# A change to a kernel

A Trainium2 kernel in Tile for eight cores. Each change is traced through the code before it is run; then its result is given, and at the end why.

## The inputs

From the reference program:

~~~python
kernel_name = 'mk_rec_standalone_d1_rec_r8_242de6'
_drawn_inputs = setup_float32
def setup_float32(seed: int=0):
    np.random.seed(seed)
    _w = jnp.asarray
    def _rec_inputs():
        import jax
        import jax.numpy as jnp
        _rk = jax.random.key(0)
        r_x = -0.000718957 + 1.00057 * jax.random.normal(jax.random.fold_in(_rk, 1), (512, 40, 32), jnp.float32)
        return r_x
    r_x = _rec_inputs()
    def _L0_rec_setup():
        import jax, jax.numpy as jnp
        import numpy as np
        B, F0, D = (256, 40, 32)
        LAYER0, LAYER1 = (128, 128)
        key = jax.random.key(0)
        k1, k2, k3 = jax.random.split(key, 3)
        x = jax.random.normal(k1, (B, F0, D), dtype=jnp.float32)
        W0 = jax.random.normal(k2, (F0, F0, LAYER0), dtype=jnp.float32) * 0.05
        b0 = jnp.zeros((LAYER0,), dtype=jnp.float32)
        W1 = jax.random.normal(k3, (F0, LAYER0 // 2, LAYER1), dtype=jnp.float32) * 0.05
        b1 = jnp.zeros((LAYER1,), dtype=jnp.float32)
        return {'x': x, 'W0': W0, 'b0': b0, 'W1': W1, 'b1': b1}
    _L0_rec_all = _L0_rec_setup()
    _L0_rec_in = {k: v for k, v in _L0_rec_all.items() if k in ('W0', 'b0', 'W1', 'b1')}
    del _L0_rec_all
    return {'r_x': r_x, 'L0_rec_W0': _L0_rec_in['W0'], 'L0_rec_b0': _L0_rec_in['b0'], 'L0_rec_W1': _L0_rec_in['W1'], 'L0_rec_b1': _L0_rec_in['b1']}
def setup_float32(seed=0):
    import zlib
    import numpy as np
    out = dict(_drawn_inputs(seed))
    spreads = {'L0_rec_b0': (0.0, 0.312), 'L0_rec_b1': (0.0, 0.1)}
    factors = {}
    for name, (base, spread) in spreads.items():
        noise = np.random.default_rng([zlib.crc32(name.encode()), seed]).standard_normal(out[name].shape)
        drawn = base * np.exp(spread * noise) if base else spread * noise
        out[name] = jnp.asarray(drawn.astype(out[name].dtype))
    for name, factor in factors.items():
        out[name] = (out[name] * factor).astype(out[name].dtype)
    return out
def setup_inputs():
    return {k: jnp.asarray(v).astype(jnp.bfloat16) for k, v in setup_float32(0).items()}
~~~

## The kernel

This version passes the check below.

~~~python
from contextlib import ExitStack
import numpy as np
import ml_dtypes
from concourse import bass, mybir
BF = mybir.dt.bfloat16
F32 = mybir.dt.float32
ACTF = mybir.ActivationFunctionType
ALU = mybir.AluOpType
AX = mybir.AxisListType
F, D, R = 40, 32, 128
NB = 64
CHUNKS = [8, 8, 16, 16, 8, 8]
STARTS = [sum(CHUNKS[:c]) for c in range(len(CHUNKS))]
BY_PE = 3
NT = 7
KR = 120
GD = (1, 8, 15)
GN = (7, 7, 6)
def input_shard_spec():
    return {"r_x": (("core_a", "core_b", "hbm"), None, None)}
def _pairs():
    rows = {}
    for g in range(3):
        for t in range(GN[g]):
            for p in range(39):
                rows[t, 40 * g + p] = divmod(41 * p + GD[g] + t, 40)
    for i in range(F):
        rows[6, 80 + i] = (i, i)
    assert len({frozenset(r) for r in rows.values()}) == 820
    return rows
def _consts():
    sel = np.zeros((104, 4, 128), np.float32)
    cd = np.zeros((128, NT, 56), np.float32)
    for (t, p), (i, j) in _pairs().items():
        base = 64 * (t % 2)
        sel[base + i, t // 2, p] = 1.0
        sel[base + j, t // 2, p] = 1.0
        if i == j:
            cd[p, t, 16 + i] = 2.0
        else:
            cd[p, t, 16 + i] = -1.0
            cd[p, t, 16 + j] = -1.0
    for p in range(64, 80):
        cd[p, 6, p - 64] = 1.0
    selh = np.zeros((64, 4, 128), np.float32)
    for p in range(128):
        for J in range(4):
            selh[4 * (p % 16) + J, J, p] = 1.0
    ident = np.eye(128, dtype=np.float32)
    bf = ml_dtypes.bfloat16
    return (sel.astype(bf).reshape(104, -1),
            np.concatenate([cd.reshape(128, -1), ident], 1).astype(bf),
            selh.astype(bf).reshape(64, -1))
def _ap(t, offset, dims):
    return bass.AP(tensor=t.tensor, offset=t.offset + offset, ap=[list(d) for d in dims])
def kernel(tc, ins, outs):
    nc = tc.nc
    x, w0, b0, w1, b1 = (ins[k][:] for k in ("r_x", "L0_rec_W0", "L0_rec_b0", "L0_rec_W1", "L0_rec_b1"))
    w0_rows = w0.rearrange("i j s -> (i j) s")
    out = outs[0][:, :].rearrange("(r p) f -> p r f", r=8)
    c_sel, c_rest, c_selh = _consts()
    d_sel = nc.inline_tensor(c_sel, name="c_sel")
    d_rest = nc.inline_tensor(c_rest, name="c_rest")
    d_selh = nc.inline_tensor(c_selh, name="c_selh")
    NC = len(CHUNKS)
    ncol = [nb * D for nb in CHUNKS]
    colsl = [slice(s * D, (s + nb) * D) for s, nb in zip(STARTS, CHUNKS)]
    bsl = [slice(s, s + nb) for s, nb in zip(STARTS, CHUNKS)]
    rw = lambda r: r * R
    LO = 1386
    SCR = 2360 - LO
    with (
        tc.sbuf_pool(name="const", bufs=1) as cp,
        tc.sbuf_pool(name="work", bufs=2) as wp,
        tc.tile_pool(name="scr", bufs=1, space=bass.MemoryType.DRAM) as dp,
        tc.psum_pool(name="ps_a", bufs=2) as pa,
        tc.psum_pool(name="ps_b", bufs=1) as pb,
        tc.psum_pool(name="ps_c", bufs=2) as pc,
        ExitStack() as late,
    ):
        xd = [dp.tile([F, n], BF, name=f"xd{c}") for c, n in enumerate(ncol)]
        hd = [dp.tile([64, n], BF, name=f"hd{c}") for c, n in enumerate(ncol)]
        wd = dp.tile([SCR, R], BF, name="wd")
        sel = cp.tile([104, 4, 128], BF, name="sel")
        rest = cp.tile([128, NT * 56 + 128], BF, name="rest")
        cd = rest[:, 0:NT * 56].rearrange("p (t m) -> p t m", t=NT)
        ident = rest[:, NT * 56:]
        selh = cp.tile([64, 4, 128], BF, name="selh")
        xt = [cp.tile([104, n], BF, name=f"xt{c}") for c, n in enumerate((*ncol[:3], sum(ncol[3:])))]
        wn = cp.tile([KR, NT, 128], BF, name="wn")
        wt = cp.tile([KR, NT, 128], BF, name="wt")
        v = cp.tile([KR, NT, 128], BF, name="v")
        w1s = [cp.tile([128, 4, 128], BF, name=f"w1s{i}") for i in range(5)]
        bias_b = cp.tile([128, 2], BF, name="bias_b")
        bias = cp.tile([128, 2], F32, name="bias")
        xa = [cp.tile([128, 5, n], BF, name=f"xa{c}") for c, n in enumerate(ncol)]
        ysum0 = cp.tile([128, NB], BF, name="ysum0")
        ysum1 = cp.tile([128, NB], BF, name="ysum1")
        junk = cp.tile([128, 512], BF, name="junk")
        def xcols(c):
            return (xt[c], slice(0, ncol[c])) if c < 3 else (xt[3], slice(colsl[c].start - colsl[3].start, colsl[c].stop - colsl[3].start))
        late.enter_context(tc.manual_schedule())
        def load_x(e, t, b_lo, nb, part):
            e.dma_start(out=xt[t][part:part + F, :].rearrange("p (b d) -> p b d", d=D),
                        in_=_ap(x, b_lo * F * D, [[D, F], [F * D, nb], [1, D]]))
        def load_xd(e, c):
            e.dma_start(out=xd[c][:].rearrange("i (b d) -> i b d", d=D),
                        in_=_ap(x, STARTS[c] * F * D, [[D, F], [F * D, CHUNKS[c]], [1, D]]))
        def load_xa(e, c):
            e.dma_start(out=xa[c][:].rearrange("p i n -> p (i n)"),
                        in_=xd[c][:].rearrange("(a i) n -> a (i n)", i=5)[:, None, :].to_broadcast([8, 16, 5 * ncol[c]]))
        def upper(e, g):
            e.dma_start(out=wn[40 * g:40 * g + 39, 0:GN[g], :].rearrange("p t s -> p (t s)"),
                        in_=_ap(w0, rw(GD[g]), [[rw(41), 39], [1, rw(GN[g])]]))
        def lower(e, g):
            n = 40 - GD[g] - GN[g] + 1
            e.dma_start(out=wt[40 * g:40 * g + n, 0:GN[g], :],
                        in_=_ap(w0, rw(40 * GD[g]), [[rw(41), n], [rw(40), GN[g]], [1, R]]))
        def lower_wrapped(e, g):
            n = 40 - GD[g] - GN[g] + 1
            e.dma_start(out=wt[40 * g + n:40 * g + 39, 0:GN[g], :],
                        in_=_ap(wd[:], rw(40 * GD[g] + 41 * n - LO), [[rw(41), 39 - n], [rw(40), GN[g]], [1, R]]))
        def load_w1(e, i):
            e.dma_start(out=w1s[i][:].rearrange("p j s -> p (j s)"),
                        in_=_ap(w1, rw(64 * i), [[rw(320), 8], [rw(4), 16], [1, 4 * R]]))
        sp_, ac, po = nc.sync, nc.scalar, nc.gpsimd
        nc.vector.memset(wn[:], 0.0)
        nc.vector.memset(wt[:], 0.0)
        nc.vector.memset(junk[:], 0.0)
        sp_.dma_start(out=wd[1599 - LO:SCR, :], in_=w0_rows[0:SCR - 1599 + LO, :])
        ac.dma_start(out=wd[0:1599 - LO, :], in_=w0_rows[LO:1599, :])
        load_x(sp_, 0, 0, CHUNKS[0], 0)
        ac.dma_start(out=sel[:].rearrange("p t m -> p (t m)"), in_=d_sel[:, :])
        load_x(sp_, 0, 0, CHUNKS[0], 64)
        ac.dma_start(out=rest[:], in_=d_rest[:, :])
        upper(po, 0)
        upper(po, 1)
        upper(po, 2)
        po.dma_start(out=wn[80:120, 6, :], in_=_ap(w0, 0, [[rw(41), 40], [1, R]]))
        lower(sp_, 0)
        lower(po, 1)
        lower(po, 2)
        lower_wrapped(sp_, 0)
        lower_wrapped(sp_, 1)
        lower_wrapped(sp_, 2)
        load_xd(po, 0)
        load_x(sp_, 1, STARTS[1], CHUNKS[1], 0)
        load_x(sp_, 1, STARTS[1], CHUNKS[1], 64)
        sp_.dma_start(out=selh[:].rearrange("p j m -> p (j m)"), in_=d_selh[:, :])
        with nc.allow_non_contiguous_dma(reason="biases"):
            po.dma_start(out=bias_b[:, 0:1], in_=_ap(b0, 0, [[1, 128], [1, 1]]))
        load_xa(sp_, 0)
        load_w1(po, 0)
        load_x(sp_, 2, STARTS[2], CHUNKS[2], 0)
        load_x(sp_, 2, STARTS[2], CHUNKS[2], 64)
        load_w1(sp_, 1)
        load_xd(po, 1)
        load_w1(sp_, 2)
        load_w1(po, 3)
        load_w1(sp_, 4)
        load_xd(po, 2)
        load_xa(sp_, 1)
        with nc.allow_non_contiguous_dma(reason="biases"):
            po.dma_start(out=bias_b[:, 1:2], in_=_ap(b1, 0, [[1, 128], [1, 1]]))
        load_x(sp_, 3, STARTS[3], NB - STARTS[3], 0)
        load_x(sp_, 3, STARTS[3], NB - STARTS[3], 64)
        for c in range(3, NC):
            load_xd(po, c)
        for c in range(2, NC):
            load_xa(po, c)
        z, r0, h0, h1, hr, sps = {}, {}, {}, {}, {}, {}
        def sums(c, half_):
            if half_ == 0:
                z[c] = wp.tile([128, NT, ncol[c]], BF, name="z")
            xs, cs = xcols(c)
            for t in range(4 * half_, min(4 * half_ + 4, NT)):
                if t % 2 == 0:
                    sps[c, t // 2] = pa.tile([128, 2, 512], F32, name="sp", tag="sp")
                base = 64 * (t % 2)
                nc.tensor.matmul(sps[c, t // 2][:, t % 2, :ncol[c]], lhsT=sel[base:base + F, t // 2, :],
                                 rhs=xs[base:base + F, cs], start=True, stop=True)
        def squares(c, k):
            m = min(2, NT - 2 * k)
            nc.scalar.activation(z[c][:, 2 * k:2 * k + m, :], sps[c, k][:, 0:m, :ncol[c]], ACTF.Square)
        def layer0(c):
            h0[c] = pb.tile([128, 512], F32, name="h0", tag="h0")
            for t in range(NT):
                nc.tensor.matmul(h0[c][:, :ncol[c]], lhsT=v[:, t, :], rhs=z[c][0:KR, t, :], start=t == 0, stop=t == NT - 1)
        def relu0(c):
            r0[c] = wp.tile([128, ncol[c]], BF, name="r0")
            nc.scalar.activation(r0[c][:], h0[c][:, :ncol[c]], ACTF.Relu, bias=bias[:, 0:1], scale=0.5)
        def spread_mm(c):
            hr[c] = wp.tile([128, 4, ncol[c]], BF, name="hr", bufs=3)
            n = ncol[c]
            for k in range(2):
                if c == 0:
                    ps = pc.tile([128, 2, n], F32, name="sph", tag="h1")[:]
                elif n <= 256:
                    if k == 0:
                        both = pa.tile([128, 4, 256], F32, name="sp", tag="sp")
                    ps = both[:, 2 * k:2 * k + 2, :n]
                else:
                    ps = pa.tile([128, 2, 512], F32, name="sp", tag="sp")[:, :, :n]
                sps[c, "h", k] = ps
                for q in range(2):
                    nc.tensor.matmul(ps[:, q, :], lhsT=selh[:, 2 * k + q, :], rhs=r0[c][0:64, :], start=True, stop=True)
        def spread_cp(c, k, e):
            (e.copy if e is nc.scalar else e.tensor_copy)(hr[c][:, 2 * k:2 * k + 2, :], sps[c, "h", k])
        def spread_dma(c):
            hr[c] = wp.tile([128, 4, ncol[c]], BF, name="hr", bufs=3)
            nc.sync.dma_start(out=hd[c][:], in_=r0[c][0:64, :])
            nc.sync.dma_start(out=hr[c][:].rearrange("p j n -> p (j n)"),
                              in_=hd[c][:].rearrange("(b j) n -> b (j n)", j=4)[None, :, :].to_broadcast([8, 16, 4 * ncol[c]]))
        def reduce_d(dst, src):
            with nc.allow_low_precision("sums are accumulated in fp32 and rounded once"):
                nc.vector.tensor_reduce(dst, src.rearrange("p (b d) -> p b d", d=D), axis=AX.X, op=ALU.add)
        def red0(c):
            reduce_d(ysum0[64:128, bsl[c]], r0[c][64:128, :])
        def layer1(c, i):
            if i == 0:
                h1[c] = pc.tile([128, 512], F32, name="h1", tag="h1")
            n = ncol[c]
            z1 = wp.tile([128, 4, n], BF, name="z1", bufs=6)
            nc.vector.tensor_mul(z1[:], hr[c][:], xa[c][:, i, None, :].to_broadcast([128, 4, n]))
            for J in range(4):
                nc.tensor.matmul(h1[c][:, :n], lhsT=w1s[i][:, J, :], rhs=z1[:, J, :], start=(i, J) == (0, 0), stop=(i, J) == (4, 3))
        def relu1(c):
            r0[c, 1] = wp.tile([128, ncol[c]], BF, name="r1")
            nc.scalar.activation(r0[c, 1][:], h1[c][:, :ncol[c]], ACTF.Relu, bias=bias[:, 1:2])
        def red1(c):
            reduce_d(ysum1[:, bsl[c]], r0[c, 1][:])
        def send(lo, hi, k):
            n = hi - lo
            yp = pb.tile([n, 192], F32, name="yp", tag="misc")
            nc.tensor.matmul(yp[:, 0:64], lhsT=ysum0[64:128, lo:hi], rhs=ident[64:128, 64:128], start=True, stop=True)
            nc.tensor.matmul(yp[:, 64:192], lhsT=ysum1[:, lo:hi], rhs=ident[:, :], start=True, stop=True)
            nc.vector.tensor_copy(mine[k][:], yp[:])
            cc.remote_dma_broadcast_einops(every[k][:], mine[k][:], remote_sem=cc.sems[k], repeat="R p f -> S p R f")
        def store(lo, hi, k):
            cc.wait_inc(cc.sems[k], 16, acquire=[every[k][:]])
            nc.sync.dma_start(out=out[lo:hi], in_=every[k][:])
        warm = pb.tile([128, 512], F32, name="warm", tag="h0")
        def keep_warm(k):
            for _ in range(k):
                nc.tensor.matmul(warm[:], lhsT=junk[:, 0:128], rhs=junk[:], start=True, stop=True)
        keep_warm(6)
        dps = pb.tile([128, 128], F32, name="dps", tag="misc")
        nc.scalar.activation(junk[:, 0:1], junk[:, 1:2], ACTF.Square)
        sums(0, 0)
        squares(0, 0)
        squares(0, 1)
        keep_warm(2)
        sums(0, 1)
        keep_warm(2)
        squares(0, 2)
        squares(0, 3)
        nc.vector.tensor_add(v[:], wn[:], wt[:])
        nc.vector.tensor_copy(bias[:, 0:1], bias_b[:, 0:1])
        for t in range(NT):
            nc.tensor.matmul(dps[64:120, :], lhsT=cd[0:KR, t, :], rhs=v[:, t, :], start=t == 0, stop=t == NT - 1)
        nc.vector.tensor_copy(v[64:120, 6, :], dps[64:120, :])
        sums(1, 0)
        squares(1, 0)
        squares(1, 1)
        layer0(0)
        relu0(0)
        sums(1, 1)
        squares(1, 2)
        squares(1, 3)
        spread_mm(0)
        spread_cp(0, 0, nc.vector)
        spread_cp(0, 1, nc.scalar)
        layer0(1)
        relu0(1)
        for c in range(NC):
            if c == 2:
                last = STARTS[NC - 1]
                every = [cp.tile([n, 8, 192], BF, name=f"every{n}") for n in (last, NB - last)]
                mine = [cp.tile([n, 192], BF, name=f"mine{n}") for n in (last, NB - last)]
                cc = late.enter_context(tc.collective(
                    replica_groups=[list(range(8))], shared_outs=[e[:] for e in every], sems=2))
            ahead = c + 2 < NC
            if c == 0:
                layer1(0, 0)
                spread_mm(1)
                spread_cp(1, 0, nc.scalar)
                spread_cp(1, 1, nc.scalar)
            if ahead:
                sums(c + 2, 0)
                squares(c + 2, 0)
                squares(c + 2, 1)
            if c:
                layer1(c, 0)
            layer1(c, 1)
            red0(c)
            if ahead and c:
                sums(c + 2, 1)
                squares(c + 2, 2)
                squares(c + 2, 3)
            layer1(c, 2)
            layer1(c, 3)
            if c:
                red1(c - 1)
            if c == NC - 1:
                send(0, last, 0)
            if ahead and c:
                layer0(c + 2)
                relu0(c + 2)
                if c + 2 >= BY_PE:
                    spread_dma(c + 2)
            if c == 0:
                sums(2, 1)
                squares(2, 2)
                squares(2, 3)
            layer1(c, 4)
            if c == 0:
                nc.vector.tensor_copy(bias[:, 1:2], bias_b[:, 1:2])
            if c < NC - 1:
                relu1(c)
            if c == 0:
                layer0(2)
                relu0(2)
            if ahead and c + 2 < BY_PE:
                spread_mm(c + 2)
                spread_cp(c + 2, 0, nc.vector)
                spread_cp(c + 2, 1, nc.scalar)
            if c == NC - 1:
                store(0, last, 0)
        relu1(NC - 1)
        red1(NC - 1)
        send(last, NB, 1)
        store(last, NB, 1)
~~~

## The check

Each version is built for the chip and then run in the instruction-level simulator with its race detector on. The run must end, and the outputs must be finite and agree with the reference within bounds. A version can fail by a data race, a semaphore race, a deadlock, NaN or inf, wrong values, a read of memory that it has not written, or a refusal by the build. The simulator fills memory that was never written with NaN and refuses most reads of bytes that still belong to an earlier tile. Tile gives a tile its slot at its first write; tiles of one tag take their slots in the order in which the code first writes them, while other ready work may be reordered; a deadlock over slots is found when the kernel is built.

## Change 1, to the kernel above

~~~diff
--- before.py
+++ after.py
@@ -9,9 +9,18 @@
 AX = mybir.AxisListType
 F, D, R = 40, 32, 128
 NB = 64
-CHUNKS = [8, 8, 16, 16, 8, 8]
+CHUNKS = [8, 16, 16, 16, 8]
 STARTS = [sum(CHUNKS[:c]) for c in range(len(CHUNKS))]
-BY_PE = 3
+SPREAD = "PPDDD"
+ORDER = """
+    S:00 S:01 q:00 q:01 S:02 q:02 S:03 q:03 S:10 S:11 q:10 L0:00 L0:01 L0:02 q:11 L0:03 S:12 q:12 S:13 q:13 S:20
+    r0:0 S:21 q:20 h:00 R0:0 h:01 hc:00 L0:10 q:21 L0:11 hc:01 L0:12 L0:13 p:00 S:22 r0:1 S:23 p:01 L1:00 q:22 p:02
+    L0:20 p:03 q:23 L0:21 p:04 h:10 R0:1 h:11 hc:10 L0:22 hc:11 L0:23 L1:01 r0:2 p:10 S:30 S:31 q:30 L1:02 p:11
+    L1:03 q:31 S:32 p:12 L0:30 q:32 S:33 L0:31 p:13 q:33 L0:32 L0:33 p:14 S:40 r0:3 S:41 L1:04 q:40 R0:2 L1:10 q:41
+    R0:3 r1:0 S:42 p:20 S:43 L1:11 q:42 q:43 p:21 L1:12 p:22 L1:13 p:23 L1:20 p:24 L0:40 L0:41 L0:42 L0:43 L1:14
+    p:30 r0:4 L1:21 r1:1 p:31 L1:22 p:32 L1:23 p:33 L1:24 R1:0 p:34 L1:30 r1:2 p:40 L1:31 p:41 p:42 L1:40 L1:41 p:43
+    L1:42 p:44 L1:43 R1:1 L1:44 R1:2 L1:32 r1:4 R0:4 R1:4 L1:33 L1:34 r1:3 R1:3
+""".split()
 NT = 7
 KR = 120
 GD = (1, 8, 15)
@@ -168,42 +177,38 @@
             load_xd(po, c)
         for c in range(2, NC):
             load_xa(po, c)
-        z, r0, h0, h1, hr, sps = {}, {}, {}, {}, {}, {}
-        def sums(c, half_):
-            if half_ == 0:
-                z[c] = wp.tile([128, NT, ncol[c]], BF, name="z")
+        z, z1, r0, h0, h1, hr, sps = {}, {}, {}, {}, {}, {}, {}
+        def sums(c, k):
+            if k == 0:
+                z[c] = wp.tile([128, NT, ncol[c]], BF, name="z", bufs=3)
             xs, cs = xcols(c)
-            for t in range(4 * half_, min(4 * half_ + 4, NT)):
-                if t % 2 == 0:
-                    sps[c, t // 2] = pa.tile([128, 2, 512], F32, name="sp", tag="sp")
+            sps[c, k] = pa.tile([128, 2, 512], F32, name="sp", tag="sp")
+            for t in range(2 * k, min(2 * k + 2, NT)):
                 base = 64 * (t % 2)
-                nc.tensor.matmul(sps[c, t // 2][:, t % 2, :ncol[c]], lhsT=sel[base:base + F, t // 2, :],
+                nc.tensor.matmul(sps[c, k][:, t % 2, :ncol[c]], lhsT=sel[base:base + F, k, :],
                                  rhs=xs[base:base + F, cs], start=True, stop=True)
         def squares(c, k):
             m = min(2, NT - 2 * k)
             nc.scalar.activation(z[c][:, 2 * k:2 * k + m, :], sps[c, k][:, 0:m, :ncol[c]], ACTF.Square)
-        def layer0(c):
-            h0[c] = pb.tile([128, 512], F32, name="h0", tag="h0")
-            for t in range(NT):
+        def layer0(c, k):
+            if k == 0:
+                h0[c] = pb.tile([128, 512], F32, name="h0", tag="h0")
+            for t in range(2 * k, min(2 * k + 2, NT)):
                 nc.tensor.matmul(h0[c][:, :ncol[c]], lhsT=v[:, t, :], rhs=z[c][0:KR, t, :], start=t == 0, stop=t == NT - 1)
         def relu0(c):
-            r0[c] = wp.tile([128, ncol[c]], BF, name="r0")
+            r0[c] = wp.tile([128, ncol[c]], BF, name="r0", bufs=3)
             nc.scalar.activation(r0[c][:], h0[c][:, :ncol[c]], ACTF.Relu, bias=bias[:, 0:1], scale=0.5)
-        def spread_mm(c):
-            hr[c] = wp.tile([128, 4, ncol[c]], BF, name="hr", bufs=3)
+        def spread_mm(c, k):
             n = ncol[c]
-            for k in range(2):
-                if c == 0:
-                    ps = pc.tile([128, 2, n], F32, name="sph", tag="h1")[:]
-                elif n <= 256:
-                    if k == 0:
-                        both = pa.tile([128, 4, 256], F32, name="sp", tag="sp")
-                    ps = both[:, 2 * k:2 * k + 2, :n]
-                else:
-                    ps = pa.tile([128, 2, 512], F32, name="sp", tag="sp")[:, :, :n]
-                sps[c, "h", k] = ps
-                for q in range(2):
-                    nc.tensor.matmul(ps[:, q, :], lhsT=selh[:, 2 * k + q, :], rhs=r0[c][0:64, :], start=True, stop=True)
+            if k == 0:
+                hr[c] = wp.tile([128, 4, n], BF, name="hr", bufs=3)
+            if c == 0:
+                ps = pc.tile([128, 2, n], F32, name="sph", tag="h1")[:]
+            else:
+                ps = pa.tile([128, 2, 512], F32, name="sp", tag="sp")[:, :, :n]
+            sps[c, "h", k] = ps
+            for q in range(2):
+                nc.tensor.matmul(ps[:, q, :], lhsT=selh[:, 2 * k + q, :], rhs=r0[c][0:64, :], start=True, stop=True)
         def spread_cp(c, k, e):
             (e.copy if e is nc.scalar else e.tensor_copy)(hr[c][:, 2 * k:2 * k + 2, :], sps[c, "h", k])
         def spread_dma(c):
@@ -216,14 +221,16 @@
                 nc.vector.tensor_reduce(dst, src.rearrange("p (b d) -> p b d", d=D), axis=AX.X, op=ALU.add)
         def red0(c):
             reduce_d(ysum0[64:128, bsl[c]], r0[c][64:128, :])
+        def product(c, i):
+            n = ncol[c]
+            z1[c, i] = wp.tile([128, 4, n], BF, name="z1", bufs=8)
+            nc.vector.tensor_mul(z1[c, i][:], hr[c][:], xa[c][:, i, None, :].to_broadcast([128, 4, n]))
         def layer1(c, i):
+            n = ncol[c]
             if i == 0:
                 h1[c] = pc.tile([128, 512], F32, name="h1", tag="h1")
-            n = ncol[c]
-            z1 = wp.tile([128, 4, n], BF, name="z1", bufs=6)
-            nc.vector.tensor_mul(z1[:], hr[c][:], xa[c][:, i, None, :].to_broadcast([128, 4, n]))
             for J in range(4):
-                nc.tensor.matmul(h1[c][:, :n], lhsT=w1s[i][:, J, :], rhs=z1[:, J, :], start=(i, J) == (0, 0), stop=(i, J) == (4, 3))
+                nc.tensor.matmul(h1[c][:, :n], lhsT=w1s[i][:, J, :], rhs=z1[c, i][:, J, :], start=(i, J) == (0, 0), stop=(i, J) == (4, 3))
         def relu1(c):
             r0[c, 1] = wp.tile([128, ncol[c]], BF, name="r1")
             nc.scalar.activation(r0[c, 1][:], h1[c][:, :ncol[c]], ACTF.Relu, bias=bias[:, 1:2])
@@ -246,87 +253,41 @@
         keep_warm(6)
         dps = pb.tile([128, 128], F32, name="dps", tag="misc")
         nc.scalar.activation(junk[:, 0:1], junk[:, 1:2], ACTF.Square)
-        sums(0, 0)
-        squares(0, 0)
-        squares(0, 1)
-        keep_warm(2)
-        sums(0, 1)
-        keep_warm(2)
-        squares(0, 2)
-        squares(0, 3)
-        nc.vector.tensor_add(v[:], wn[:], wt[:])
-        nc.vector.tensor_copy(bias[:, 0:1], bias_b[:, 0:1])
-        for t in range(NT):
-            nc.tensor.matmul(dps[64:120, :], lhsT=cd[0:KR, t, :], rhs=v[:, t, :], start=t == 0, stop=t == NT - 1)
-        nc.vector.tensor_copy(v[64:120, 6, :], dps[64:120, :])
-        sums(1, 0)
-        squares(1, 0)
-        squares(1, 1)
-        layer0(0)
-        relu0(0)
-        sums(1, 1)
-        squares(1, 2)
-        squares(1, 3)
-        spread_mm(0)
-        spread_cp(0, 0, nc.vector)
-        spread_cp(0, 1, nc.scalar)
-        layer0(1)
-        relu0(1)
-        for c in range(NC):
-            if c == 2:
-                last = STARTS[NC - 1]
+        def pair_weights():
+            nc.vector.tensor_add(v[:], wn[:], wt[:])
+            nc.vector.tensor_copy(bias[:, 0:1], bias_b[:, 0:1])
+            for t in range(NT):
+                nc.tensor.matmul(dps[64:120, :], lhsT=cd[0:KR, t, :], rhs=v[:, t, :], start=t == 0, stop=t == NT - 1)
+            nc.vector.tensor_copy(v[64:120, 6, :], dps[64:120, :])
+        def second_bias():
+            nc.vector.tensor_copy(bias[:, 1:2], bias_b[:, 1:2])
+        def start_h(c):
+            relu0(c)
+            if SPREAD[c] == "D":
+                spread_dma(c)
+        stages = {
+            "S": sums, "q": squares, "L0": layer0, "r0": start_h, "h": spread_mm,
+            "hc": lambda c, k: spread_cp(c, k, (nc.vector, nc.scalar)[k]),
+            "p": product, "L1": layer1, "r1": relu1, "R0": red0, "R1": red1,
+        }
+        before = {"S:02": lambda: keep_warm(2), "L0:00": pair_weights, "r1:0": second_bias}
+        last = STARTS[NC - 1]
+        sent = False
+        cc = None
+        for n_done, item in enumerate(ORDER):
+            name, at = item.split(":")
+            at = [int(a) for a in at]
+            if item == "p:20":
                 every = [cp.tile([n, 8, 192], BF, name=f"every{n}") for n in (last, NB - last)]
                 mine = [cp.tile([n, 192], BF, name=f"mine{n}") for n in (last, NB - last)]
                 cc = late.enter_context(tc.collective(
                     replica_groups=[list(range(8))], shared_outs=[e[:] for e in every], sems=2))
-            ahead = c + 2 < NC
-            if c == 0:
-                layer1(0, 0)
-                spread_mm(1)
-                spread_cp(1, 0, nc.scalar)
-                spread_cp(1, 1, nc.scalar)
-            if ahead:
-                sums(c + 2, 0)
-                squares(c + 2, 0)
-                squares(c + 2, 1)
-            if c:
-                layer1(c, 0)
-            layer1(c, 1)
-            red0(c)
-            if ahead and c:
-                sums(c + 2, 1)
-                squares(c + 2, 2)
-                squares(c + 2, 3)
-            layer1(c, 2)
-            layer1(c, 3)
-            if c:
-                red1(c - 1)
-            if c == NC - 1:
+            if item in before:
+                before[item]()
+            stages[name](*at)
+            if not sent and name == "L1" and {f"R0:{NC - 2}", f"R1:{NC - 2}"} <= set(ORDER[:n_done]):
                 send(0, last, 0)
-            if ahead and c:
-                layer0(c + 2)
-                relu0(c + 2)
-                if c + 2 >= BY_PE:
-                    spread_dma(c + 2)
-            if c == 0:
-                sums(2, 1)
-                squares(2, 2)
-                squares(2, 3)
-            layer1(c, 4)
-            if c == 0:
-                nc.vector.tensor_copy(bias[:, 1:2], bias_b[:, 1:2])
-            if c < NC - 1:
-                relu1(c)
-            if c == 0:
-                layer0(2)
-                relu0(2)
-            if ahead and c + 2 < BY_PE:
-                spread_mm(c + 2)
-                spread_cp(c + 2, 0, nc.vector)
-                spread_cp(c + 2, 1, nc.scalar)
-            if c == NC - 1:
-                store(0, last, 0)
-        relu1(NC - 1)
-        red1(NC - 1)
+                sent = True
+        store(0, last, 0)
         send(last, NB, 1)
         store(last, NB, 1)
~~~

### Trace

1. Hunks in order.
 - `CHUNKS`: six chunks become `[8, 16, 16, 16, 8]`; `SPREAD` and `ORDER` added. Touches `ncol`, `colsl`, `bsl`, `xt`, `xa`, `xd`, `hd`, `last`.
 - `sums`/`squares`/`layer0` go by pair index `k`; `z` and `r0` get 3 buffers; PSUM tags `sp`, `h0`.
 - `spread_mm(c, k)`: `hr` allocated at `k == 0`; the 256-column shared tile goes; tags `h1` (c = 0) and `sp`.
 - `product` split from `layer1`; `z1` is keyed and has 8 buffers.
 - The main sequence becomes a loop over `ORDER` with `stages` and `before`; `send(0, last, 0)` is behind a condition on `ORDER[:n_done]`; `store(0, last, 0)` follows the loop. Touches `mine`, `every`, `cc.sems`, tag `misc`.

2. Shapes. The chunks sum to 64; `STARTS` = [0, 8, 24, 40, 56]; `ncol` = [256, 512, 512, 512, 256]. `xt` widths are 256, 512, 512, 768. `load_x(sp_, 3, STARTS[3], NB - STARTS[3], 0)` loads 24 rows, 768 columns. `xcols(3)` gives 0:512 and `xcols(4)` gives 512:768, both inside. `load_xd` and `load_xa` cover chunks 0, 1, 2 explicitly and 3, 4 by `range(3, NC)` and `range(2, NC)`. `last` = 56, so `every` is [56, 8, 192] and [8, 8, 192]. All closes.

3. PSUM. `sp` is 4 KiB, two buffers: 4 banks. `h0` and `misc` one bank each, `h1` two: 8 in all. `sph` with n = 256 is 2 KiB, one bank. A 512-column `spread_mm` half writes `ps[:, q, :]`, 2 KiB, one bank per matmul, as the Trainium skill's PSUM page requires (a matmul output fits one bank).

4. Does tag `sp` ever need a third live tile in written order? First trips: S:00, S:01, q:00, q:01, S:02, q:02, S:03, q:03, S:10, S:11, q:10, q:11, S:12. Middle: S:22 comes after q:20 and q:21; h:10 and h:11 come after q:22 and q:23; S:30 comes after hc:10 and hc:11. End: S:40 after q:32, S:41 after q:33, S:42 after q:40, S:43 after q:41. Every slot's reader precedes its next writer, so no cycle here.

5. `h0`, one buffer: `warm` is last written before S:02; L0:00 follows. L0:10 follows r0:0, L0:20 follows r0:1, L0:30 follows r0:2, L0:40 follows r0:3. `h1`, two: h:00, h:01, hc:00, hc:01, then L1:00 and L1:10; L1:20 follows r1:0, L1:30 follows r1:1, L1:40 follows r1:2. Each closes.

6. SBUF rings.
 - `z` (3): S:30 follows L0:03; S:40 follows L0:13.
 - `r0` (3): r0:3 follows h:01 and R0:0; r0:4 follows h:11 and R0:1.
 - `hr` (3): r0:3 allocates `hr[3]` after p:04; r0:4 allocates `hr[4]` after p:14.
 - `z1` (8): the 25th product, p:44, reuses p:31's place, read by L1:31, already earlier. p:14 is the 10th, reusing p:01, read by L1:01, earlier.
 - `r1` (2): r1:2 follows R1:0; r1:4 follows R1:1; r1:3 follows R1:2.
 Growth is about 20 KiB in `z1`, and `z` and `z1` together stay near 54 KiB, far below the roughly 208 KiB usable.

7. Producers before readers. `pair_weights` runs before L0:00, so `v` and bias column 0 exist before layer 0 and r0:0. `second_bias` runs before r1:0, the first `relu1`. p:00 follows hc:01, p:10 follows hc:11, p:20 follows r0:2 (whose `start_h` issues `spread_dma`). Each L1 item follows its p item: for example p:43 before L1:43 and p:44 before L1:44. Accumulation runs `start` at (0, 0) and `stop` at (4, 3), and groups of chunks 3 and 4 interleave in different `h1` banks, so neither start clears the other's bits. Closes.

8. Is `send(0, last, 0)` ever reached? The condition is `not sent and name == "L1" and {f"R0:{NC - 2}", f"R1:{NC - 2}"} <= set(ORDER[:n_done])`. With NC = 5 the set is {R0:3, R1:3}. R0:3 stands early, before r1:0. R1:3 appears once. The last items of `ORDER` are `L1:32 r1:4 R0:4 R1:4 L1:33 L1:34 r1:3 R1:3`. Trips:
 - at L1:44, the prefix holds R1:0 and R1:1, not R1:3: false.
 - at L1:33, it holds R1:4, R1:2, R1:1, R1:0: false.
 - at L1:34, the same: false.
 - at R1:3, the last item, `name` is "R1" and the prefix excludes the item itself: false.
 No L1 item follows R1:3. `sent` remains False and the body never runs. The loop has no `else`, and nothing after it tests `sent`.

9. What depends on that send? In it, `cc.remote_dma_broadcast_einops(every[k][:], mine[k][:], remote_sem=cc.sems[k], ...)` is the only line that increments `cc.sems[0]` and the only writer of `every[0]`. All eight cores run the same code, so no peer sends it either. After the loop `store(0, last, 0)` still executes `cc.wait_inc(cc.sems[0], 16, acquire=[every[k][:]])`: the value stays 0 where 16 is asked. `send(last, NB, 1)` uses `cc.sems[1]`, so it cannot satisfy this wait.

10. Could it show first as a read of unwritten memory? The DMA `nc.sync.dma_start(out=out[lo:hi], in_=every[k][:])` would read `every[0]`, but it stands behind the acquire wait in `store`, which never passes. How the builder treats a shared output with no local writer is not printed. On the printed lines, the wait comes first.

11. Could a fault earlier on the way end the run sooner? Steps 2 to 7 found none: reductions R0 and R1 exist for all five chunks, and `send(last, NB, 1)` follows R0:4 and R1:4 for its columns 56:64. The removed second `keep_warm(2)` only drops writes to `warm`, which nobody reads.

12. Weighing. The missing send is certain on every schedule, because it is decided in Python when the kernel is traced: the reordering that finishes chunk 4 before chunk 3 leaves the send's trigger without any later L1 item. The forecast is a hang at the first store's wait on `cc.sems[0]`, whether found at build or in simulation. A complaint over unwritten `every[0]` is a weaker second.

Verdict before the run: it deadlocks (chance of passing: 3 in 100).

### Result

The version deadlocked.

~~~text
concourse.bass_interp.DeadlockException: Deadlock detected!
 Core 0 deadlocked waiting for Sem101 (collective_0_88), sem=0 is_ge 16 in instruction I-936
 Core 0 deadlocked waiting for Sem97 (barrier_Pool_Activation_PE_DVE_SP_release), sem=0 is_ge 1 in instruction I-883
~~~

## Trying a fix

Step 8 found it, and step 9 the consequence: Sem101 (`collective_0_88`), at 0 where I-936 asks 16, is likely `cc.sems[0]`. Sem97 at I-883 likely waits for the engine held there. The first send must be issued unconditionally, after `R1:3` and before its store.

~~~diff
--- before.py
+++ after.py
@@ -273,5 +273,4 @@
         before = {"S:02": lambda: keep_warm(2), "L0:00": pair_weights, "r1:0": second_bias}
         last = STARTS[NC - 1]
-        sent = False
         cc = None
         for n_done, item in enumerate(ORDER):
@@ -286,7 +285,5 @@
                 before[item]()
             stages[name](*at)
-            if not sent and name == "L1" and {f"R0:{NC - 2}", f"R1:{NC - 2}"} <= set(ORDER[:n_done]):
-                send(0, last, 0)
-                sent = True
+        send(0, last, 0)
         store(0, last, 0)
         send(last, NB, 1)
~~~

After the loop all ten reductions are written, so `mine[0]` takes complete columns 0:56, and eight senders each add 2, giving the 16 asked. The two `yp` tiles share the one `misc` buffer, but the first is copied out before the second is written. The hang had hidden the comparison of values and any race involving the first broadcast; the rings recounted in `ORDER` close, so that risk is small. Chance of passing: 92 in 100.

The patched version passed the check.

The pass confirms the missing send as the cause; the patch cures it. "must be issued unconditionally" is too strong: a guard that comes true would also do, as with `L1:44`, `r1:4` and `R1:4` moved behind `R1:3` in `ORDER`. What it gives up is the guard, and with it an early send in any other order. The readings of Sem101 and Sem97 remain guesses, marked likely. The patched version was not run on a chip.

## Why change 1 failed

Declaring a count does not produce it: each count announced on a slot needs traced increments behind it, since the reads of the acquired buffer and the kernel's end both wait for it. The rule comes from the code and the settled semantics of `cc.wait_inc`. A chip would hang too, since no core sends. In the original kernel the call stood unguarded by any finished item, under `if c == NC - 1:`, which comes true in the last trip.

The trace in hindsight. Step 8 decided it, by running the guard to the end of `ORDER`; step 9 tied it to the count of 16.

Step 9 is false in "still executes `cc.wait_inc(cc.sems[0], 16, acquire=[every[k][:]])`": the call executes nothing, and the later read of `every[0]` waits. The cause stands.

Step 6 is false in "Growth is about 20 KiB in `z1`": two more buffers of 4 KiB are 8 KiB; with 7 for `z` and 1 for `r0`, 16 KiB in all.

Step 2 is slightly false in "`load_xd` and `load_xa` cover chunks 0, 1, 2 explicitly": that holds for `load_xd`, but `load_xa` names only chunks 0 and 1, and `range(2, NC)` covers 2, 3 and 4. Every chunk is still loaded.

The result settles step 10's doubt: the wait was reported, with no complaint about unwritten `every[0]`. The trace named no separate second fault, and the patched version showed none.

To carry over. When a hand-written order triggers a send from a condition on items already done, run that condition to the end of the list and check that each count declared has its send traced.
